# A change to a kernel

A Trainium2 kernel in raw Bass. Each change is traced through the code before it is run; then its result is given, and at the end why.

## The inputs

The reference program's inputs, by name, type and shape:

~~~text
x: float32 [8, 224, 512]
ctx_1024: float32 [8, 750, 512]
fside_1xSxS2_0: float32 [1, 224, 750]
mask_BxS2_bk0: bool [8, 750]
L0_xattn_in_proj_w: float32 [1536, 512]
L0_xattn_in_proj_b: float32 [1536]
L0_xattn_out_proj_w: float32 [512, 512]
L0_xattn_out_proj_b: float32 [512]
L0_ffn_prototypes: float32 [32, 512]
L0_ffn_B: float32 [32, 16, 512]
L0_ffn_A: float32 [32, 512, 16]
L0_ffn_bias: float32 [32, 512]
L0_ffn_temp: float32 []
~~~

## The kernel

This version passes the check below. Parts that the changes do not touch are left out, as marked.

~~~python
import itertools
import numpy as np
from contextlib import ExitStack
import concourse.bass as bass
from concourse import mybir
F32 = mybir.dt.float32
F32R = mybir.dt.float32r
U8 = mybir.dt.uint8
ALU = mybir.AluOpType
ACT = mybir.ActivationFunctionType
AX = mybir.AxisListType
P = 128
B, T, E = 8, 224, 512
S = 750
H, D = 16, 32
NP, RK = 32, 16
KT = E // P
HG = P // D
NG = H // HG
TC = 2
TW = T // TC
# ... lines 22 to 30 left out
def apart(eng, passed):
    eng.sem_inc(passed, 1)
def layer_norm_stats(nc, eng, x, stats, mv, veps, sem, n, passed):
    apart(eng, passed)
# ... lines 35 to 37 left out
    apart(eng, passed)
# ... lines 39 to 41 left out
    return nc.vector.tensor_scalar(veps[:, :], mv[:, :, 1], EPS, None, ALU.add)
def rsqrt_refined(nc, eng, sd, veps, r, t, sem, n):
# ... lines 44 to 49 left out
    nc.vector.tensor_scalar(t[:, 2, :], t[:, 1, :], -0.5, 1.5, ALU.mult, ALU.add).then_inc(sem, 1)
# ... lines 51 to 53 left out
def cut(tensor, at, shape):
    flat = tensor[:, :, :].rearrange("p a b -> p (a b)")
    return flat[0:shape[0], at:at + shape[1] * shape[2]].rearrange("p (a b) -> p a b", a=shape[1])
HC = 376
HALF_AT = (0, S - HC)
K_AT = (0, 2)
UNITS = B * UB
BT = ST // 2
NSC = 3
NPB = 3
CHUNKS_AT = (20, 23, 26, 29, UB + 1, UB + 2, UB + 3, UB + 9, UB + 10, UB + 13, UB + 17, UB + 18)
# ... lines 65 to 73 stand in the diff
KEY_TILES = [(KEYS, i) for i in range(2 * NG)]
VALUE_TILES = [(VALUES, s) for s in range(ST)]
QUERY_TILES = [(QUERIES, j) for j in range(NG // 2)]
FIRST_TILES = KEY_TILES + QUERY_TILES + VALUE_TILES
NEXT_TILES = [tile for half in range(2) for pair in itertools.zip_longest(
# ... lines 79 to 99 left out
    last = UB
# ... lines 101 to 124 left out
class Shared:
    def __init__(self, nc, ctx):
        def sb(name, shape, dt=F32):
            return ctx.enter_context(nc.sbuf_tensor(name, shape, dt))
        self.ident = sb("ident", [P, P])
        self.w_hi = [sb(f"w_hi{j}", [P, KT, E], F32R) for j in range(3)]
        self.w_lo = [sb(f"w_lo{j}", [P, KT, E], F32R) for j in range(3)]
        self.ctx_raw = sb("ctx_raw", [P, KT, HC])
        self.kq_parts = sb("kq_parts", [P, 1, 4 * HC + 4 * T])
        self.at_in = cut(self.kq_parts, 0, [P, NG, T])
        self.x_res = cut(self.kq_parts, NG * T, [TW, TC, E])
# ... lines 136 to 145 stand in the diff
        self.at_hi_ready = ctx.enter_context(nc.semaphore("at_hi_ready"))
        self.at_ready = ctx.enter_context(nc.semaphore("at_ready"))
        self.xb_ready = ctx.enter_context(nc.semaphore("xb_ready"))
        self.o_ready = ctx.enter_context(nc.semaphore("o_ready"))
# ... lines 150 to 158 stand in the diff
    apart(eng, passed)
# ... lines 160 to 169 stand in the diff
        def sb(name, shape, dt=F32):
            return ctx.enter_context(nc.sbuf_tensor(name, shape, dt))
        def sem(name):
            return ctx.enter_context(nc.semaphore(name))
        def ps(name, shape):
            return ctx.enter_context(nc.psum_tensor(name, shape, F32))
        ident, w_hi, w_lo, ctx_raw = sh.ident, sh.w_hi, sh.w_lo, sh.ctx_raw
        xt_hi, xt_lo = sh.at_hi, sh.at_lo
# ... lines 178 to 186 stand in the diff
        neg_bias = sb("neg_bias", [TW, TC, S])
        score_sb = sb("score_sb", [P, NSC, S])
        scores = score_sb[0:TW, :, :]
        probs_sb = [sb(f"probs_sb{p}", [P, HG * ST, TW]) for p in range(NPB)]
        w_stage = [cut(probs_sb[p], 0, [P, KT, E]) for p in (2, 0, 1)]
        ctx_raw_b = cut(v_sb[0], 0, [P, KT, HC])
        wf_stage = [cut(ctx_raw, r * E, [P, 1, E])[:, 0, :] for r in range(2)]
        mask_u8 = sb("mask_u8", [B, S], U8)
        mask_f = cut(score_sb, 0, [B, 1, S])
        k_hi = [cut(sh.kq_parts, r * HC, [P, 1, HC])[:, 0, :].bitcast(F32R) for r in range(2)]
        k_lo = [cut(sh.kq_parts, (2 + r) * HC, [P, 1, HC])[:, 0, :].bitcast(F32R) for r in range(2)]
        k_hi += [cut(v_sb[1], 2 * j * HC, [P, 1, HC])[:, 0, :].bitcast(F32R) for j in range(2)]
        k_lo += [cut(v_sb[1], (2 * j + 1) * HC, [P, 1, HC])[:, 0, :].bitcast(F32R) for j in range(2)]
        q_hi = [cut(sh.kq_parts, 4 * HC, [P, 2, T]).bitcast(F32R), cut(v_sb[1], 4 * HC, [P, 2, T]).bitcast(F32R)]
        q_lo = [cut(sh.kq_parts, 4 * HC + 2 * T, [P, 2, T]).bitcast(F32R), cut(v_sb[1], 4 * HC + 2 * T, [P, 2, T]).bitcast(F32R)]
        x_in = sh.xb
# ... lines 203 to 215 left out
        rsum_t = sb("rsum_t", [P, T])
        attn = [sb(f"attn{p}", [P, T]) for p in range(2)]
# ... lines 218 to 220 left out
        acc = [ps(f"acc{j}", [P, 512]) for j in range(2)]
# ... lines 222 to 252 left out
        xt_ps_ready = sem("xt_ps_ready")
# ... lines 254 to 278 left out
        passed = sem("passed2")
# ... lines 280 to 282 left out
        def _(eng):
# ... lines 284 to 327 left out
            def store_attn(n):
                b, g = divmod(n, NG)
                eng.wait_ge(attn_ready, n + 1)
                eng.dma_start(attn_t[b, g * P:(g + 1) * P, :], attn[n % 2][:, :]).then_inc(attn_stored[n % 2], 16)
            for k in range(KT):
                eng.dma_start(w_stage[1][:, k, :], w_in_t[k * P:(k + 1) * P, E:2 * E]).then_inc(wk_loaded[k], 16)
                eng.dma_start(ctx_raw[:, k, :], ctx_t[0, k * P:(k + 1) * P, 0:HC]).then_inc(ctx0_loaded[0][k], 16)
# ... lines 335 to 344 left out
            eng.dma_start(bv_row[:, :], bv.partition_broadcast(SW)).then_inc(bv_loaded, 16)
# ... lines 346 to 355 left out
            eng.wait_ge(xt_ps_ready, TC)
# ... lines 357 to 364 left out
            eng.dma_start(sh.bo_row[:, :], b_out.partition_broadcast(TW)).then_inc(sh.bo_loaded, 16)
            eng.wait_ge(ctx_ready[0], KT * 2)
            load_half(1, 1)
            for w in range(UNITS + 4):
# ... lines 369 to 375 left out
                if b < B - 2:
# ... lines 377 to 382 left out
                    if u == 16:
                        eng.wait_ge(xt_ps_ready, TC * (b + 2))
                        load_x(b + 2)
                if b == B - 1 and u in ATTENDED_AT:
                    n = ATTENDED_AT[u]
                    if n == 0:
                        for r in range(2):
                            eng.wait_ge(k_stored[r], 32 * (2 + NG * (B - 1)))
# ... lines 391 to 400 stand in the diff
            eng.wait_ge(ident_zero, 1)
            eng.affine_select(out=ident[:, :], in_=ident[:, :], compare_op=ALU.not_equal, fill=1.0,
                              base=0, pattern=[[-1, P]], channel_multiplier=1).then_inc(ident_ready, 1)
            def split(b, f, k):
# ... lines 405 to 408 left out
                eng.tensor_scalar(ctx_hi[f][:, k, :], src, 1.0, 0.0, ALU.mult, ALU.add).then_inc(ctx_hi_done[f], 1)
                eng.wait_ge(ctx_hi_done[f], KT * b + k + 1)
                eng.tensor_tensor(ctx_lo[f][:, k, :], src, ctx_hi[f][:, k, :].bitcast(F32), ALU.subtract)\
# ... lines 412 to 424 left out
            def split_weights(i):
                j, k = divmod(i, KT)
                eng.wait_ge(wf_loaded[i % 2], 16 * (i // 2 + 1))
                eng.tensor_scalar(w_hi[j][:, k, :], wf_stage[i % 2], 1.0, 0.0, ALU.mult, ALU.add)\
                   .then_inc(wf_hi_done, 1)
                eng.wait_ge(wf_hi_done, i + 1)
                eng.tensor_tensor(w_lo[j][:, k, :], wf_stage[i % 2], w_hi[j][:, k, :].bitcast(F32), ALU.subtract)\
# ... lines 432 to 438 left out
            eng.tensor_scalar(mask_f[:, 0, :], mask_u8[:, :], MASKED, 0.0, ALU.mult, ALU.add).then_inc(mask_ready, 1)
# ... lines 440 to 442 left out
            for w in range(UNITS):
# ... lines 444 to 466 left out
                if b == B - 1 and u in SPLITS_AT:
                    n = SPLITS_AT[u]
                    if n < 2:
                        eng.wait_ge(acc_ready, NT * B)
                    else:
                        eng.wait_ge(sh.o_ready, TC * (n - 1))
                    split_attended(eng, sh, at_part[n % 2], sh.at_loaded, n + 1, n, passed)
                if b == B - 1 and u in BIASES_AT:
# ... lines 475 to 484 stand in the diff
        def _(eng):
            def high_tile(b, n):
                kind, i = tiles_of(b)[n]
                src = acc[n % 2]
# ... lines 489 to 496 left out
                if kind == QUERIES:
# ... lines 498 to 501 left out
                    for m in range(2):
                        g = 2 * i + m
                        nc.scalar.activation(q_hi[r][:, m, :], src[:, m * T:(m + 1) * T], ACT.Identity,
                                             bias=nbq[:, g:g + 1]).then_inc(q_hi_ready, 1)
            def high_x(b, c, src):
                if b and c == 0:
                    eng.wait_ge(acc_ready, NT * (b - 1) + NT)
                eng.wait_ge(xt_ps_ready, TC * b + c + 1)
                nc.scalar.activation(xt_hi[:, :, c * TW:(c + 1) * TW],
                                     src[:, 0:KT * TW].rearrange("p (k t) -> p k t", k=KT),
                                     ACT.Copy).then_inc(xt_hi_ready, 1)
# ... lines 513 to 517 left out
            def copy(w):
# ... lines 519 to 522 left out
                nc.scalar.activation(probs_sb[q % NPB][0:SW, h * ST + BT:(h + 1) * ST, :],
                                     prob_ps[1][0:SW, 0:BT * TW].rearrange("p (s t) -> p s t", s=BT),
                                     ACT.Copy).then_inc(prob_copied[1], 1)
            def sums_out(n):
                eng.wait_ge(out_ready, n + 1)
                nc.scalar.activation(rsum_t[:, :], out_ps[:, 256:256 + T], ACT.Copy).then_inc(rsum_t_ready, 1)
            def high_queries(k):
                eng.wait_ge(wq_loaded[k], 16)
                nc.scalar.activation(w_hi[0][:, k, :], w_stage[0][:, k, :], ACT.Copy, scale=-SCALE)\
                    .then_inc(wq_hi_ready, 1)
            def high_values(k):
                eng.wait_ge(wv_loaded[k], 16)
                nc.scalar.activation(w_hi[2][:, k, :], w_stage[2][:, k, :], ACT.Copy).then_inc(wv_hi_ready, 1)
            for k in range(KT):
                eng.wait_ge(wk_loaded[k], 16)
                nc.scalar.activation(w_hi[1][:, k, :], w_stage[1][:, k, :], ACT.Copy).then_inc(wk_hi_ready, 1)
                eng.wait_ge(ctx0_loaded[0][k], 16)
                nc.scalar.activation(ctx_hi[0][:, k, :], ctx_raw[:, k, :], ACT.Copy).then_inc(ctx_hi_done[0], 1)
            eng.wait_ge(bias_col_loaded, 16)
            for n in range(NT):
# ... lines 543 to 548 left out
                if n < 2:
                    for k in range(2 * n, 2 * n + 2):
                        eng.wait_ge(ctx0_loaded[1][k], 16)
                        nc.scalar.activation(ctx_hi[1][:, k, :], ctx_raw_b[:, k, :], ACT.Copy)\
# ... lines 553 to 582 left out
        def _(eng):
            def low_tile(b, n):
                kind, i = tiles_of(b)[n]
                src = acc[n % 2]
                if kind == KEYS:
# ... lines 588 to 590 left out
                    nc.vector.scalar_tensor_tensor(
                        k_lo[r][:, 0:SH[f]], src[:, 0:SH[f]], bias_col[:, NG + g:NG + g + 1],
                        k_hi[r][:, 0:SH[f]].bitcast(F32), ALU.add, ALU.subtract).then_inc(k_ready, 1)
                elif kind == VALUES:
# ... lines 595 to 601 left out
                    nc.vector.tensor_tensor(v_sb[b % 2][0:SW, i, :], src[0:SW, :], bv_row[:, :], ALU.add)\
                        .then_inc(v_ready, 1)
                else:
                    r, before = query_staging(b, i)
                    eng.wait_ge(q_hi_ready, NG * b + 2 * i + 2)
                    for m in range(2):
                        g = 2 * i + m
                        last = nc.vector.scalar_tensor_tensor(
                            q_lo[r][:, m, :], src[:, m * T:(m + 1) * T], nbq[:, g:g + 1],
                            q_hi[r][:, m, :].bitcast(F32), ALU.add, ALU.subtract)
                    last.then_inc(q_ready, 1)
            def low_x(b, c, src):
                eng.wait_ge(xt_hi_ready, TC * b + c + 1)
                nc.vector.tensor_tensor(xt_lo[:, :, c * TW:(c + 1) * TW],
                                        src[:, 0:KT * TW].rearrange("p (k t) -> p k t", k=KT),
                                        xt_hi[:, :, c * TW:(c + 1) * TW].bitcast(F32), ALU.subtract)\
# ... lines 618 to 621 left out
            def x_variance(b):
                eng.wait_ge(stat_step, 2 * TC * b + TC)
                for c in range(TC):
                    nc.vector.bn_aggr(mv[:, c, :], stats[:, c, :]).then_inc(stat_step, 1)
                eng.wait_ge(stat_step, 2 * TC * (b + 1))
                nc.vector.tensor_scalar(veps[:, :], mv[:, :, 1], EPS, None, ALU.add).then_inc(veps_ready, 1)
            def residual(b, c):
                if c == 0:
# ... lines 630 to 636 stand in the diff
                nc.vector.bn_stats(stats[:, c, :], sh.x1_first[:, c, :]).then_inc(stat_step, 1)
            def normalise_rows():
                eng.wait_ge(newton_step, 4 * B + 4)
                eng.wait_ge(wf_lo_done, len(w_dram) * KT)
                for c in range(TC):
                    last = nc.vector.tensor_scalar(sh.y2[:, c, :], sh.x1_first[:, c, :], mv[:, c, 0:1],
                                                   nwt[:, 3, c:c + 1], ALU.subtract, ALU.mult)
                last.then_inc(sh.y2_ready, 1)
            def newton(b):
# ... lines 646 to 650 left out
                nc.vector.tensor_scalar(nwt[:, 2, :], nwt[:, 1, :], -0.5, 1.5, ALU.mult, ALU.add)\
# ... lines 652 to 654 left out
            def normalise(b, c):
                eng.wait_ge(newton_step, 4 * b + 4)
                nc.vector.tensor_scalar(x_in[:, c, :], x_in[:, c, :], mv[:, c, 0:1], nwt[:, 3, c:c + 1],
                                        ALU.subtract, ALU.mult).then_inc(xn_ready, 1)
            def low_queries(k):
                eng.wait_ge(wq_hi_ready, k + 1)
                nc.vector.scalar_tensor_tensor(w_lo[0][:, k, :], w_stage[0][:, k, :], -SCALE,
                                               w_hi[0][:, k, :].bitcast(F32), ALU.mult, ALU.subtract)\
                    .then_inc(wq_ready, 1)
            def low_values(k):
                eng.wait_ge(wv_hi_ready, k + 1)
                nc.vector.tensor_tensor(w_lo[2][:, k, :], w_stage[2][:, k, :], w_hi[2][:, k, :].bitcast(F32),
                                        ALU.subtract).then_inc(wv_ready, 1)
# ... lines 668 to 671 left out
            def add(w):
# ... lines 673 to 676 left out
                nc.vector.tensor_tensor_reduce(
                    out=scores[:, w % NSC, :], in0=score_ps[:, at:at + S], in1=neg_bias[:, w // HG % TC, :],
                    scale=1.0, scalar=FMAX, op0=ALU.add, op1=ALU.min,
# ... lines 680 to 694 left out
            def output(n):
                eng.wait_ge(rsum_t_ready, n + 1)
                eng.wait_ge(attn_stored[n % 2], 1 + 16 * (n // 2))
                nc.vector.tensor_tensor(attn[n % 2][:, :], out_ps[:, 0:T], rsum_t[:, :], ALU.mult)\
# ... lines 699 to 702 left out
            for k in range(KT):
                eng.wait_ge(wk_hi_ready, k + 1)
                nc.vector.tensor_tensor(w_lo[1][:, k, :], w_stage[1][:, k, :], w_hi[1][:, k, :].bitcast(F32),
                                        ALU.subtract).then_inc(wk_ready, 1)
                eng.wait_ge(ctx_hi_done[0], k + 1)
                nc.vector.tensor_tensor(ctx_lo[0][:, k, :], ctx_raw[:, k, :], ctx_hi[0][:, k, :].bitcast(F32),
                                        ALU.subtract).then_inc(ctx_ready[0], 1)
# ... lines 710 to 712 left out
            for n in range(NT):
# ... lines 714 to 718 left out
                if n == NT - 1:
# ... lines 720 to 722 left out
                    add(0)
                    add(1)
                low_tile(0, n)
                if n < 2:
                    for k in range(2 * n, 2 * n + 2):
                        eng.wait_ge(ctx_hi_done[1], k + 1)
                        nc.vector.tensor_tensor(ctx_lo[1][:, k, :], ctx_raw_b[:, k, :],
# ... lines 730 to 792 left out
        def _(eng):
# ... lines 794 to 842 left out
            def project_out(n, m0, m1):
                for m in range(m0, m1):
                    c, r = divmod(m, 3 * NG)
                    k, (a, d) = r // 3, PASSES[r % 3]
                    if m == 0:
                        eng.wait_ge(sh.at_ready, n + 1)
                    if r == 0:
                        if n == 0:
                            kind, count = tile_count(NT * B - TC + c)
                            eng.wait_ge(evacuated[kind], count)
                        else:
                            eng.wait_ge(sh.x1_ready, TC * (n - 1) + c + 1)
                    last = nc.tensor.matmul(acc[c][0:TW, :], at_part[n % 2][a][:, k, c * TW:(c + 1) * TW],
                                            w_part[d][0][:, k, :], start=(r == 0), stop=(r == 3 * NG - 1))
                    if r == 3 * NG - 1:
                        last.then_inc(sh.o_ready, 1)
            def turn_x(b, c, dst):
# ... lines 860 to 863 left out
                last.then_inc(xt_ps_ready, 1)
# ... lines 865 to 881 left out
            def turn(w, j):
# ... lines 883 to 886 left out
                for s in range(BT):
                    last = nc.tensor.transpose(prob_ps[j][0:SW, s * TW:(s + 1) * TW],
                                               scores[:, w % NSC, (BT * j + s) * SW:(BT * j + s + 1) * SW],
                                               ident[0:TW, 0:TW])
# ... lines 891 to 905 left out
            def turn_sums(n):
                eng.wait_ge(rsum_wide_ready, n + 1)
                for c in range(TC):
                    last = nc.tensor.transpose(out_ps[:, 256 + c * TW:256 + (c + 1) * TW],
                                               rsum_wide[:, c, :, :].rearrange("t r d -> t (r d)"),
                                               ident[0:TW, 0:TW])
# ... lines 912 to 924 left out
            for w in range(UNITS + 2):
# ... lines 926 to 941 left out
                for n, step in out:
                    project_out(n, step, step + 2)
# ... lines 944 to 946 left out
                for n, step in out:
                    project_out(n, step + 2, step + 4)
# ... lines 949 to 951 left out
def finish(nc, x, attn_t, protos, protos_t, f_bias, temp, out, sh):
    with ExitStack() as ctx:
        def sb(name, shape, dt=F32):
            return ctx.enter_context(nc.sbuf_tensor(name, shape, dt))
        def sem(name):
            return ctx.enter_context(nc.semaphore(name))
        def ps(name, shape):
            return ctx.enter_context(nc.psum_tensor(name, shape, F32))
        PM = P // RK
        MT = NP // PM
        pt_stage = sb("pt_stage", [P, KT, NP])
        pt_hi = sb("pt_hi", [P, KT, NP], F32R)
        pt_lo = sb("pt_lo", [P, KT, NP], F32R)
        protos_sb = sb("protos_sb", [NP, E])
        squares = sb("squares", [TW, E])
        proto_squares = sb("proto_squares", [NP, E])
        p2 = sb("p2", [NP, 1])
        bst_raw = sb("bst_raw", [P, E])
        bst_hi = sb("bst_hi", [P, E], F32R)
        bst = sb("bst", [P, E], F32R)
        temp_col = sb("temp_col", [TW, 1])
        t_neg = sb("t_neg", [TW, 1])
# ... lines 974 to 980 stand in the diff
        yt_hi = sb("yt_hi", [P, KT, T], F32R)
        yt_lo = sb("yt_lo", [P, KT, T], F32R)
        stats = sb("stats2", [TW, TC, 6])
        mv = sb("mv2", [TW, TC, 2])
# ... lines 985 to 989 left out
        dot = sb("dot", [NP, T])
        d2 = sb("d2", [TW, TC, NP])
        dist = sb("dist", [TW, TC, NP])
        near = sb("near", [TW, TC, NP])
# ... lines 994 to 1000 left out
        pick = sb("pick", [TW, 2, TC, NP])
        route = sb("route", [TW, TC, NP])
        route_st = sb("route_st", [TW, TC, 4, NP], F32R)
        route_wide = sb("route_wide", [TW, TC, NP, RK])
        route_t = sb("route_t", [P, T], F32R)
        h_sb = sb("h_sb", [P, MT, T])
        gated = sb("gated", [P, MT, T])
        g_hi = sb("g_hi", [P, MT, T], F32R)
        g_lo = sb("g_lo", [P, MT, T], F32R)
        y_out = [sb(f"y_out{c}", [TW, E]) for c in range(TC)]
        big = [ps(f"big{c}", [P, 512]) for c in range(TC)]
        tr = [ps(f"tr{c}", [P, 512]) for c in range(TC)]
        dot_ps = ps("dot_ps", [P, 512])
        route_ps = ps("route_ps", [P, 512])
        h_ps = [ps(f"h_ps{j}", [P, 512]) for j in range(2)]
# ... lines 1016 to 1022 stand in the diff
        p2_ready = sem("p2_ready")
        passed = sem("passed3")
        at_more_loaded = sem("at_more_loaded")
        xr_more_loaded = sem("xr_more_loaded")
        iota_ready = sem("iota_ready")
        o_ready, x1_ready, y2_ready = sh.o_ready, sh.x1_ready, sh.y2_ready
        ln_step = sem("ln_step3")
        veps_ready = sem("veps_ready3")
        sd_ready = sem("sd_ready3")
        x2_ready = sem("x2_ready")
        yt_ps_ready = sem("yt_ps_ready")
        yt_hi_ready = sem("yt_hi_ready")
# ... lines 1035 to 1044 left out
        route_st_ready = sem("route_st_ready")
# ... lines 1046 to 1062 left out
        block = ctx.enter_context(nc.Block())
        @block.sync
        def _(eng):
            for started in (*y_stored,):
                eng.sem_inc(started, 1)
            def store(b):
                for c in range(TC):
                    eng.wait_ge(y_ready, 1 + TC * b + c + 1)
# ... lines 1071 to 1079 stand in the diff
                eng.wait_ge(y_stored[c], 1 + 16 * B)
        @block.gpsimd
        def _(eng):
# ... lines 1083 to 1099 stand in the diff
        def _(eng):
            for started in (wide_ready, g_hi_ready, x2_ready):
                eng.sem_inc(started, 1)
            def deviation(b):
                eng.wait_ge(veps_ready, b)
                nc.scalar.activation(sd[:, :], veps[:, :], ACT.Sqrt).then_inc(sd_ready, 1)
            def norm(b):
                eng.wait_ge(y2_ready, b + 1)
                for c in range(TC):
                    eng.wait_ge(yt_ps_ready, TC * b + c + 1)
                    nc.scalar.activation(yt_hi[:, :, c * TW:(c + 1) * TW],
                                         tr[c][:, 0:KT * TW].rearrange("p (k t) -> p k t", k=KT),
                                         ACT.Copy).then_inc(yt_hi_ready, 1)
# ... lines 1113 to 1116 left out
            def copy_h(b, j):
                eng.wait_ge(h_ps_ready, 2 * b + j + 1)
                nc.scalar.activation(h_sb[:, 2 * j:2 * j + 2, :],
                                     h_ps[j][:, 0:2 * T].rearrange("p (m t) -> p m t", m=2),
                                     ACT.Copy).then_inc(h_ready, 1)
# ... lines 1122 to 1127 left out
            def widen_route(b):
                eng.wait_ge(route_ready, b + 1)
                nc.scalar.activation(route_wide[:, :, :, :],
                                     route[:, :, :].unsqueeze(3).broadcast_to([TW, TC, NP, RK]),
                                     ACT.Copy).then_inc(wide_ready, 1)
            def route_turned(b):
                eng.wait_ge(route_ps_ready, 1 + b + 1)
                nc.scalar.activation(route_t[:, :], route_ps[:, 0:T], ACT.Copy).then_inc(route_t_ready, 1)
            def experts(b):
                eng.wait_ge(gated_ready, b + 1)
                nc.scalar.activation(g_hi[:, :, :], gated[:, :, :], ACT.Copy).then_inc(g_hi_ready, 1)
            norm(0)
            eng.wait_ge(pt_loaded, 16)
            nc.scalar.activation(pt_hi[:, :, :], pt_stage[:, :, :], ACT.Copy).then_inc(small_step, 1)
            eng.wait_ge(protos_loaded, 16)
            nc.scalar.activation(proto_squares[:, :], protos_sb[:, :], ACT.Square, accum_out=p2[:, :])\
# ... lines 1144 to 1157 stand in the diff
                route_turned(b)
                experts(b)
                if b + 2 < B:
                    deviation(b + 2)
# ... lines 1162 to 1168 left out
                widen_route(b + 1)
# ... lines 1170 to 1172 left out
            for c in range(TC):
# ... lines 1174 to 1176 left out
                nc.scalar.activation(g_hi[:, :, c * TW:(c + 1) * TW], gated[:, :, c * TW:(c + 1) * TW], ACT.Copy)\
# ... lines 1178 to 1180 left out
        def _(eng):
            for started in (y_ready,):
                eng.sem_inc(started, 1)
            def small_first():
# ... lines 1185 to 1199 stand in the diff
                nc.vector.tensor_tensor(t_abs[:, :], temp_col[:, :], t_neg[:, :], ALU.max).then_inc(small_step, 1)
# ... lines 1201 to 1211 stand in the diff
            def norm(b):
                eng.wait_ge(x1_ready, TC * (b + 1))
                layer_norm_stats(nc, eng, x1_of(b), stats, mv, veps, ln_step, 9 * (b - 1), passed)\
                    .then_inc(veps_ready, 1)
            def normalise(b):
# ... lines 1217 to 1219 left out
                for c in range(TC):
                    last = nc.vector.tensor_scalar(y2[:, c, :], x1_of(b)[:, c, :], mv[:, c, 0:1],
                                                   nwt[:, 3, c:c + 1], ALU.subtract, ALU.mult)
                last.then_inc(y2_ready, 1)
            def yt_low(b):
                for c in range(TC):
                    eng.wait_ge(yt_hi_ready, TC * b + c + 1)
                    nc.vector.tensor_tensor(yt_lo[:, :, c * TW:(c + 1) * TW],
                                            tr[c][:, 0:KT * TW].rearrange("p (k t) -> p k t", k=KT),
                                            yt_hi[:, :, c * TW:(c + 1) * TW].bitcast(F32), ALU.subtract)\
                        .then_inc(yt_ready, 1)
            def routing_dot(b):
                eng.wait_ge(dot_ps_ready, b + 1)
                nc.vector.tensor_scalar(dot[:, :], dot_ps[0:NP, 0:T], -2.0, p2[:, 0:1], ALU.mult, ALU.add)\
                    .then_inc(dot_ready, 1)
            def routing(b):
                n = TOPS * b
                eng.wait_ge(dot_t_ready, b + 1)
                eng.wait_ge(x2_ready, 1 + TC * (b + 1))
                for c in range(TC):
                    last = nc.vector.tensor_scalar(d2[:, c, :], dot_ps[0:TW, 256 + c * NP:256 + (c + 1) * NP],
                                                   x2[:, c:c + 1], 0.0, ALU.add, ALU.max)
                last.then_inc(d2_ready, 1)
                eng.wait_ge(dist_ready, b + 1)
                nc.vector.tensor_scalar(near[:, :, :], dist[:, :, :], -1.0, None, ALU.mult).then_inc(top_step, 1)
                eng.wait_ge(top_step, n + 1)
                apart(eng, passed)
                for c in range(TC):
                    nc.vector.max(top[:, c, :], near[:, c, :]).then_inc(top_step, 1)
                eng.wait_ge(top_step, n + 3)
                nc.vector.tensor_tensor(gap[:, :], top[:, :, 1], top[:, :, 0], ALU.subtract).then_inc(gap_ready, 1)
                for c in range(TC):
                    nc.vector.max_index(top_at[:, c, :], top[:, c, :], near[:, c, :]).then_inc(top_step, 1)
                eng.wait_ge(top_step, n + 5)
                nc.vector.tensor_copy(top_f[:, :, :], top_at[:, :, 0:2]).then_inc(top_step, 1)
            def routing_weights(b):
                n = TOPS * b
                eng.wait_ge(ez_ready, b + 1)
                nc.vector.tensor_scalar(ez1[:, :], ez[:, :], 1.0, None, ALU.add).then_inc(top_step, 1)
                eng.wait_ge(top_step, n + 7)
                nc.vector.reciprocal(wt[:, 0, :], ez1[:, :]).then_inc(top_step, 1)
                eng.wait_ge(top_step, n + 8)
                nc.vector.tensor_tensor(wt[:, 1, :], wt[:, 0, :], ez[:, :], ALU.mult).then_inc(top_step, 1)
                eng.wait_ge(top_step, n + 9)
                for j in range(2):
                    for c in range(TC):
                        last = nc.vector.tensor_scalar(pick[:, j, c, :], iota[:, :], top_f[:, c, j:j + 1],
                                                       wt[:, j, c:c + 1], ALU.is_equal, ALU.mult)
                last.then_inc(top_step, 1)
                eng.wait_ge(top_step, n + 10)
                eng.wait_ge(wide_ready, 1 + b)
                nc.vector.tensor_tensor(route[:, :, :], pick[:, 0, :, :], pick[:, 1, :, :], ALU.add)\
                    .then_inc(route_ready, 1)
                eng.wait_ge(route_ready, b + 1)
                eng.wait_ge(route_ps_ready, 1 + b)
                two = [TW, TC, 2, NP]
                nc.vector.tensor_copy(route_st[:, :, 0:2, :], route[:, :, :].unsqueeze(2).broadcast_to(two))\
                    .then_inc(route_st_ready, 1)
                eng.wait_ge(route_st_ready, 2 * b + 1)
                nc.vector.tensor_tensor(route_st[:, :, 2:4, :], route[:, :, :].unsqueeze(2).broadcast_to(two),
                                        route_st[:, :, 0:2, :].bitcast(F32), ALU.subtract)\
                    .then_inc(route_st_ready, 1)
            def gate(b):
                eng.wait_ge(h_ready, 2 * b + 2)
                eng.wait_ge(g_hi_ready, 1 + b)
                for c in range(TC):
                    eng.wait_ge(wide_ps_ready, TC * b + c + 1)
                    last = nc.vector.tensor_tensor(gated[:, :, c * TW:(c + 1) * TW],
                                                   big[c][:, 0:MT * TW].rearrange("p (m t) -> p m t", m=MT),
                                                   h_sb[:, :, c * TW:(c + 1) * TW], ALU.mult)
                last.then_inc(gated_ready, 1)
            def gated_low(b):
                eng.wait_ge(g_hi_ready, 1 + b + 1)
                nc.vector.tensor_tensor(g_lo[:, :, :], gated[:, :, :], g_hi[:, :, :].bitcast(F32), ALU.subtract)\
                    .then_inc(g_ready, 1)
            def result(b, c):
                eng.wait_ge(y_ps_ready, TC * b + c + 1)
                eng.wait_ge(y_stored[c], 1 + 16 * b)
                nc.vector.tensor_tensor(y_out[c][:, :], h_ps[c][0:TW, :], x1_of(b)[:, c, :], ALU.add)\
                    .then_inc(y_ready, 1)
            def tail_gate(c):
                eng.wait_ge(h_ready, 2 * LAST + 2)
                eng.wait_ge(wide_ps_ready, TC * LAST + c + 1)
                nc.vector.tensor_tensor(gated[:, :, c * TW:(c + 1) * TW],
                                        big[c][:, 0:MT * TW].rearrange("p (m t) -> p m t", m=MT),
                                        h_sb[:, :, c * TW:(c + 1) * TW], ALU.mult).then_inc(tail_gated, 1)
            def tail_low(c):
                eng.wait_ge(tail_g_hi, c + 1)
                nc.vector.tensor_tensor(g_lo[:, :, c * TW:(c + 1) * TW], gated[:, :, c * TW:(c + 1) * TW],
                                        g_hi[:, :, c * TW:(c + 1) * TW].bitcast(F32), ALU.subtract)\
# ... lines 1310 to 1326 stand in the diff
                if b:
                    result(b - 1, 1)
                gate(b)
                routing_dot(b + 1)
# ... lines 1331 to 1335 left out
                routing(b + 1)
# ... lines 1337 to 1340 left out
                routing_weights(b + 1)
# ... lines 1342 to 1352 left out
        def _(eng):
            for started in (route_ps_ready,):
                eng.sem_inc(started, 1)
            def three_passes(out_ap, left, right, tiles, first=True, last=True):
                n = 0
                for k in range(tiles):
                    for a, c in ((0, 0), (0, 1), (1, 0)):
                        ins = nc.tensor.matmul(out_ap, left(a, k), right(c, k), start=(first and n == 0),
                                               stop=(last and n == 3 * tiles - 1))
                        n += 1
                return ins
            def w_of(j):
                return lambda a, k: (w_hi, w_lo)[a][j][:, k, :]
            def project_out(b, c):
                if c == 0:
                    eng.wait_ge(at_ready, b + 1)
                if b > EARLY:
# ... lines 1370 to 1376 stand in the diff
                for c in range(TC):
                    for k in range(KT):
                        last = nc.tensor.transpose(tr[c][:, k * TW:(k + 1) * TW], y2[:, c, k * P:(k + 1) * P],
                                                   ident[0:TW, 0:TW])
                    last.then_inc(yt_ps_ready, 1)
            def distances(b):
                eng.wait_ge(yt_ready, TC * (b + 1))
                three_passes(dot_ps[0:NP, 0:T], lambda a, k: (pt_hi, pt_lo)[a][:, k, :],
                             lambda c, k: (yt_hi, yt_lo)[c][:, k, :], KT).then_inc(dot_ps_ready, 1)
            def down(b, j, m):
# ... lines 1387 to 1392 left out
                last = three_passes(h_ps[j][:, m * T:(m + 1) * T],
                                    lambda a, k: (w_hi, w_lo)[a][1][:, k, tile * P:(tile + 1) * P],
# ... lines 1395 to 1397 left out
            def transpose_dot(b):
                eng.wait_ge(dot_ready, b + 1)
                apart(eng, passed)
                for c in range(TC):
                    last = nc.tensor.transpose(dot_ps[0:TW, 256 + c * NP:256 + (c + 1) * NP],
                                               dot[:, c * TW:(c + 1) * TW], ident[0:NP, 0:NP])
                last.then_inc(dot_t_ready, 1)
            def transpose_routes(b):
                eng.wait_ge(wide_ready, 1 + b + 1)
                for c in range(TC):
                    if b < LAST:
                        eng.wait_ge(x1_ready, TC * min(b + EARLY + 1, LAST) + c + 1)
                    else:
                        eng.wait_ge(gated_ready, LAST)
                    for m in range(MT):
                        last = nc.tensor.transpose(
                            big[c][:, m * TW:(m + 1) * TW],
                            route_wide[:, c, m * PM:(m + 1) * PM, :].rearrange("t n r -> t (n r)"),
                            ident[0:TW, 0:TW])
                    last.then_inc(wide_ps_ready, 1)
                eng.wait_ge(route_st_ready, 2 * b + 2)
                for c in range(TC):
                    last = nc.tensor.transpose(route_ps[:, c * TW:(c + 1) * TW],
                                               route_st[:, c, :, :].rearrange("t r n -> t (r n)").bitcast(F32),
                                               ident[0:TW, 0:TW])
                last.then_inc(route_ps_ready, 1)
            def up(b, c, m0=0, m1=MT):
# ... lines 1425 to 1431 left out
                three_passes(h_ps[c][0:TW, :],
                             lambda a, k: (g_hi, g_lo)[a][:, m0 + k, c * TW:(c + 1) * TW],
                             lambda a, k: (w_hi, w_lo)[a][2][:, m0 + k, :], m1 - m0, first=(m0 == 0), last=False)
                if m1 == MT:
                    eng.wait_ge(route_t_ready, b + 1)
                    nc.tensor.matmul(h_ps[c][0:TW, :], route_t[:, c * TW:(c + 1) * TW], bst[:, :],
                                     start=False, stop=True).then_inc(y_ps_ready, 1)
            transpose_y(0)
            for c in range(TC):
                project_out(EARLY, c)
            eng.wait_ge(pt_ready, 1)
# ... lines 1443 to 1455 stand in the diff
                distances(b + 1)
                if ahead < B:
                    project_out(ahead, 0)
                    transpose_dot(b + 1)
                    project_out(ahead, 1)
# ... lines 1461 to 1477 left out
def build(nc, x, ctx_t, bias, mask, w_in_t, b_in, bv, w_out_t, b_out, protos, protos_t, fb_t, fa_t, f_bias, temp,
          out):
    scratch = {
        "q": nc.dram_tensor("q_parts", [B, 2, E, T], F32, kind="Internal").ap(),
        "k": nc.dram_tensor("k_parts", [B, 2, E, S], F32, kind="Internal").ap(),
        "v": nc.dram_tensor("v_all", [B, NG, SW, ST, P], F32, kind="Internal").ap(),
        "mask": nc.dram_tensor("mask_rows", [B, S], F32, kind="Internal").ap(),
    }
    attn_t = nc.dram_tensor("attn_t", [B, E, T], F32, kind="Internal").ap()
    with ExitStack() as ctx:
        sh = Shared(nc, ctx)
        weave(nc, x, ctx_t, bias, mask, w_in_t, b_in, bv, b_out, scratch, attn_t, (w_out_t, fb_t, fa_t), sh)
        finish(nc, x, attn_t, protos, protos_t, f_bias, temp, out, sh)
def kernel(**inputs):
# ... lines 1492 to 1495 left out
    laid = {
        "x": inputs["x"],
        "ctx_t": inputs["ctx_1024"].transpose(0, 2, 1),
        "bias": inputs["fside_1xSxS2_0"].reshape(T, S),
        "mask": inputs["mask_BxS2_bk0"],
        "w_in_t": w_in.T,
        "b_in": b_in.reshape(3 * KT, P).T,
        "bv": b_in[2 * E:],
        "w_out_t": inputs["L0_xattn_out_proj_w"].T,
        "b_out": inputs["L0_xattn_out_proj_b"],
        "protos": inputs["L0_ffn_prototypes"],
        "protos_t": inputs["L0_ffn_prototypes"].T,
        "fb_t": fb.reshape(NP * RK, E).T,
        "fa_t": fa.transpose(0, 2, 1).reshape(NP * RK, E),
        "f_bias": inputs["L0_ffn_bias"],
        "temp": inputs["L0_ffn_temp"].reshape(1),
# ... lines 1512 to 1518 left out
    out = nc.dram_tensor("out", (B, T, E), F32, kind="ExternalOutput").ap()
# ... lines 1520 to 1522 left out
~~~

## The check

Each version is built for the chip and then run in the instruction-level simulator with its race detector on. The run must end, and the outputs must be finite and agree with the reference within bounds. A version can fail by a data race, a semaphore race, a deadlock, NaN or inf, wrong values, a read of memory that it has not written, or a refusal by the build. The simulator fills memory that was never written with NaN and refuses most reads of bytes that still belong to an earlier tile. The race detector takes semaphore waits and drains, with what follows from them, as order. Queue order serves between TensorE's matmuls and transposes, except in the row-tile case below; on another engine it does not order a compute instruction's write after an earlier compute instruction's read, whatever the distance. It also counts as data races, when nothing orders them, two engines on one PSUM bank and 32-partition quadrant, reads included; two matmuls from different row tiles of one tiling mode into one bank and quadrant; and two Pool instructions in which different Q7 cores both read or both write the same 16 partitions, the cores being counted from each operand's start partition. A wait on an engine's compute instruction covers its earlier compute instructions. Most reads of SBUF or PSUM bytes last written under another tensor's name are refused, padding included.

## Change 1, to the kernel above

~~~diff
--- before.py
+++ after.py
@@ -65,9 +65,10 @@
 EARLY = 3
 OUT_AT = (8, 15, 22)
 OUT_UNITS = tuple(tuple(u for u in range(first, first + 7) if u % UG != 1)[0:6] for first in OUT_AT)
-SPLITS_AT = {5: 0, 11: 1, 19: 2, 26: 3}
-BIASES_AT = {7: 0, 15: 1, 22: 2, 29: 3}
-ATTENDED_AT = {2: 0, 9: 1, 17: 2, 24: 3}
+SPLITS_AT = {5: 0, 11: 1, 19: 2, 24: 3, 29: 4}
+BIASES_AT = {7: 0, 13: 1, 20: 2, 26: 3}
+ROWS_AT = {2: 0, 9: 1, 17: 2, 24: 3, 31: 4}
+ATTENDED_AT = {2: 0, 9: 1, 17: 2, 22: 3, 27: 4}
 MASKED = 2.0 ** 127
 BIAS_MAX = 2.0 ** 126
 KEYS, VALUES, QUERIES = "keys", "values", "queries"
@@ -136,10 +137,15 @@
         self.y2 = cut(self.ctx_raw, 0, [TW, TC, E])
         self.v_first = sb("v_first", [P, ST, E])
         self.x1_first = cut(self.v_first, 0, [TW, EARLY * TC, E])
+        self.ctx_hi_first = sb("ctx_hi_first", [P, KT, HC], F32R)
+        self.ctx_lo_first = sb("ctx_lo_first", [P, KT, HC], F32R)
         self.at_hi = sb("at_hi", [P, KT, T], F32R)
         self.at_lo = sb("at_lo", [P, KT, T], F32R)
         self.bo_row = sb("bo_row", [TW, E])
         self.xb = sb("xb", [TW, TC, E])
+        self.at_part = [(cut(self.ctx_hi_first, 0, [P, KT, T]), cut(self.ctx_lo_first, 0, [P, KT, T])),
+                        (self.at_hi, self.at_lo)]
+        self.xbs = [self.xb, self.x_res]
         self.at_loaded = ctx.enter_context(nc.semaphore("at_loaded"))
         self.xr_loaded = ctx.enter_context(nc.semaphore("xr_loaded"))
         self.bo_loaded = ctx.enter_context(nc.semaphore("bo_loaded"))
@@ -150,9 +156,10 @@
         self.x1_ready = ctx.enter_context(nc.semaphore("x1_ready"))
         self.y2_ready = ctx.enter_context(nc.semaphore("y2_ready"))
         self.attn_stored = [ctx.enter_context(nc.semaphore(f"attn_stored{p}")) for p in range(2)]
-def load_attended(eng, sh, x, attn_t, b, at_loaded, xr_loaded):
+def load_attended(eng, sh, attn_t, b, at_loaded):
     eng.dma_start(sh.at_in, attn_t[b].rearrange("(g p) t -> p g t", p=P)).then_inc(at_loaded, 16)
-    eng.dma_start(sh.x_res, x[b].rearrange("(c t) e -> t c e", c=TC)).then_inc(xr_loaded, 16)
+def load_rows(eng, xb, x, b, xr_loaded):
+    eng.dma_start(xb[:, :, :], x[b].rearrange("(c t) e -> t c e", c=TC)).then_inc(xr_loaded, 16)
 def split_attended(eng, sh, part, at_loaded, loads, b, passed):
     hi, lo = part
     eng.wait_ge(at_loaded, 16 * loads)
@@ -160,10 +167,10 @@
     eng.tensor_scalar(hi[:, :, :], sh.at_in, 1.0, 0.0, ALU.mult, ALU.add).then_inc(sh.at_hi_ready, 1)
     eng.wait_ge(sh.at_hi_ready, b + 1)
     eng.tensor_tensor(lo[:, :, :], sh.at_in, hi[:, :, :].bitcast(F32), ALU.subtract).then_inc(sh.at_ready, 1)
-def add_output_bias(eng, sh, xr_loaded, loads):
+def add_output_bias(eng, sh, xb, xr_loaded, loads):
     eng.wait_ge(xr_loaded, 16 * loads)
     for c in range(TC):
-        last = eng.tensor_tensor(sh.xb[:, c, :], sh.x_res[:, c, :], sh.bo_row[:, :], ALU.add)
+        last = eng.tensor_tensor(xb[:, c, :], xb[:, c, :], sh.bo_row[:, :], ALU.add)
     last.then_inc(sh.xb_ready, 1)
 def weave(nc, x, ctx_t, bias, mask, w_in_t, b_in, bv, b_out, scratch, attn_t, w_dram, sh):
     with ExitStack() as ctx:
@@ -178,9 +185,9 @@
         attn_stored = sh.attn_stored
         NBLK = 3
         MROW = NBLK * D
-        ctx_hi = [sb(f"ctx_hi{f}", [P, KT, HC], F32R) for f in range(2)]
-        ctx_lo = [sb(f"ctx_lo{f}", [P, KT, HC], F32R) for f in range(2)]
-        at_part = [(cut(ctx_hi[0], 0, [P, KT, T]), cut(ctx_lo[0], 0, [P, KT, T])), (sh.at_hi, sh.at_lo)]
+        ctx_hi = [sh.ctx_hi_first, sb("ctx_hi_second", [P, KT, HC], F32R)]
+        ctx_lo = [sh.ctx_lo_first, sb("ctx_lo_second", [P, KT, HC], F32R)]
+        at_part = sh.at_part
         k_st = [sb(f"k_st{p}", [MROW + 1, HG, S], F32R) for p in range(2)]
         q_st = [sb(f"q_st{p}", [MROW + 1, HG, T], F32R) for p in range(2)]
         v_sb = [sh.v_first, sb("v_second", [P, ST, E])]
@@ -391,10 +398,16 @@
                         eng.wait_ge(q_stored[0], 32 * (1 + 2 * (B - 1)))
                     else:
                         eng.wait_ge(sh.at_ready, n)
-                        eng.wait_ge(sh.xb_ready, n)
                     for p in range(2):
                         eng.wait_ge(attn_stored[p], 1 + 32 * (n + 1))
-                    load_attended(eng, sh, x, attn_t, n, sh.at_loaded, sh.xr_loaded)
+                    load_attended(eng, sh, attn_t, n, sh.at_loaded)
+                if b == B - 1 and u in ROWS_AT:
+                    n = ROWS_AT[u]
+                    if n == 0:
+                        eng.wait_ge(xt_ps_ready, TC * B)
+                    if n >= 2:
+                        eng.wait_ge(sh.x1_ready, TC * (n - 1))
+                    load_rows(eng, sh.xbs[n % 2], x, n, sh.xr_loaded)
         @block.gpsimd
         def _(eng):
             eng.memset(ident[:, :], 0.0).then_inc(ident_zero, 1)
@@ -475,10 +488,7 @@
                     n = BIASES_AT[u]
                     if n == 0:
                         eng.wait_ge(sh.bo_loaded, 16)
-                        eng.wait_ge(xt_ps_ready, TC * B)
-                    else:
-                        eng.wait_ge(sh.x1_ready, TC * n)
-                    add_output_bias(eng, sh, sh.xr_loaded, n + 1)
+                    add_output_bias(eng, sh, sh.xbs[n % 2], sh.xr_loaded, n + 1)
             root(B)
             widen(B * NG - 1)
         @block.scalar
@@ -630,7 +640,7 @@
                     eng.wait_ge(sh.xb_ready, b + 1)
                     eng.wait_ge(weigh_done, NG * (B - 1))
                 eng.wait_ge(sh.o_ready, TC * b + c + 1)
-                nc.vector.tensor_tensor(sh.x1_first[:, TC * b + c, :], acc[c][0:TW, :], sh.xb[:, c, :], ALU.add)\
+                nc.vector.tensor_tensor(sh.x1_first[:, TC * b + c, :], acc[c][0:TW, :], sh.xbs[b % 2][:, c, :], ALU.add)\
                     .then_inc(sh.x1_ready, 1)
             def row_stats(c):
                 eng.wait_ge(sh.x1_ready, c + 1)
@@ -974,7 +984,7 @@
         t_abs = sb("t_abs", [TW, 1])
         inv_t = sb("inv_t", [TW, 1])
         iota = sb("iota", [TW, NP])
-        ident, w_hi, w_lo, at_hi, at_lo, xb = sh.ident, sh.w_hi, sh.w_lo, sh.at_hi, sh.at_lo, sh.xb
+        ident, w_hi, w_lo, at_part, xbs = sh.ident, sh.w_hi, sh.w_lo, sh.at_part, sh.xbs
         at_ready, xb_ready = sh.at_ready, sh.xb_ready
         x1 = sb("x1", [TW, B - EARLY, TC, E])
         y2 = sh.y2
@@ -1016,7 +1026,9 @@
         pt_loaded = sem("pt_loaded")
         protos_loaded = sem("protos_loaded")
         small_loaded = sem("small_loaded")
+        temp_loaded = sem("temp_loaded")
         bst_ready = sem("bst_ready")
+        bst_split = sem("bst_split")
         small_step = sem("small_step")
         small_ready = sem("small_ready")
         pt_ready = sem("pt_ready")
@@ -1071,9 +1083,9 @@
                     eng.dma_start(out[b, c * TW:(c + 1) * TW, :], y_out[c][:, :]).then_inc(y_stored[c], 16)
             eng.dma_start(pt_stage[:, :, :], protos_t.rearrange("(k p) n -> p k n", p=P)).then_inc(pt_loaded, 16)
             eng.dma_start(protos_sb[:, :], protos).then_inc(protos_loaded, 16)
+            eng.dma_start(temp_col[:, :], temp.partition_broadcast(TW)).then_inc(temp_loaded, 16)
             for r in range(4):
                 eng.dma_start(bst_raw[r * NP:(r + 1) * NP, :], f_bias).then_inc(small_loaded, 16)
-            eng.dma_start(temp_col[:, :], temp.partition_broadcast(TW)).then_inc(small_loaded, 16)
             for b in range(B):
                 store(b)
             for c in range(TC):
@@ -1083,17 +1095,20 @@
             eng.iota(iota[:, :], [[1, NP]], 0, 0, allow_small_or_imprecise_dtypes=True).then_inc(iota_ready, 1)
             def load(b):
                 eng.wait_ge(at_ready, b)
-                eng.wait_ge(xb_ready, b)
-                load_attended(eng, sh, x, attn_t, b, at_more_loaded, xr_more_loaded)
+                load_attended(eng, sh, attn_t, b, at_more_loaded)
+                eng.wait_ge(x1_ready, TC * (b - 1))
+                load_rows(eng, xbs[b % 2], x, b, xr_more_loaded)
             def split(b):
-                eng.wait_ge(o_ready, TC * b)
+                eng.wait_ge(o_ready, TC * (b - 1))
                 eng.wait_ge(y2_ready, b - EARLY)
-                split_attended(eng, sh, (at_hi, at_lo), at_more_loaded, b - EARLY, b, passed)
-                eng.wait_ge(x1_ready, TC * b)
-                add_output_bias(eng, sh, xr_more_loaded, b - EARLY)
+                if b == EARLY + 2:
+                    eng.wait_ge(route_st_ready, 2)
+                split_attended(eng, sh, at_part[b % 2], at_more_loaded, b - EARLY - 1, b, passed)
+                add_output_bias(eng, sh, xbs[b % 2], xr_more_loaded, b - EARLY - 1)
+            add_output_bias(eng, sh, xbs[(EARLY + 1) % 2], sh.xr_loaded, EARLY + 2)
             for p in range(2):
                 eng.wait_ge(sh.attn_stored[p], 1 + 16 * B * NG // 2)
-            for b in range(EARLY + 1, B):
+            for b in range(EARLY + 2, B):
                 load(b)
                 split(b)
         @block.scalar
@@ -1144,14 +1159,14 @@
                 .then_inc(p2_ready, 1)
             eng.wait_ge(p2_ready, 1)
             deviation(1)
-            eng.wait_ge(small_loaded, 16 * 5)
-            nc.scalar.activation(bst_hi[:, :], bst_raw[:, :], ACT.Copy).then_inc(bst_ready, 1)
             distance_root(0)
             eng.wait_ge(small_ready, 1)
             second_weight(0)
+            eng.wait_ge(small_loaded, 16 * 4)
+            nc.scalar.activation(bst_hi[:, :], bst_raw[:, :], ACT.Copy).then_inc(bst_ready, 1)
+            widen_route(0)
             copy_h(0, 0)
             copy_h(0, 1)
-            widen_route(0)
             norm(1)
             for b in range(LAST):
                 projecting = b + EARLY + 2 < B
@@ -1185,15 +1200,8 @@
                 eng.wait_ge(small_step, 1)
                 nc.vector.tensor_tensor(pt_lo[:, :, :], pt_stage[:, :, :], pt_hi[:, :, :].bitcast(F32), ALU.subtract)\
                     .then_inc(pt_ready, 1)
-            def small_later():
-                eng.wait_ge(bst_ready, 1)
-                for r in range(4):
-                    rows = slice(r * NP, (r + 1) * NP)
-                    if r % 2 == 0:
-                        nc.vector.tensor_copy(bst[rows, :], bst_hi[rows, :].bitcast(F32))
-                    else:
-                        nc.vector.tensor_tensor(bst[rows, :], bst_raw[rows, :], bst_hi[rows, :].bitcast(F32),
-                                                ALU.subtract)
+            def temperature():
+                eng.wait_ge(temp_loaded, 16)
                 nc.vector.tensor_scalar(t_neg[:, :], temp_col[:, :], -1.0, 0.1, ALU.mult, ALU.max)\
                     .then_inc(small_step, 1)
                 eng.wait_ge(small_step, 2)
@@ -1201,11 +1209,21 @@
                 eng.wait_ge(small_step, 3)
                 nc.vector.reciprocal(inv_t[:, :], t_abs[:, :]).then_inc(small_ready, 1)
                 eng.wait_ge(iota_ready, 1)
+            def expert_bias():
+                eng.wait_ge(bst_ready, 1)
+                for r in range(4):
+                    rows = slice(r * NP, (r + 1) * NP)
+                    if r % 2 == 0:
+                        last = nc.vector.tensor_copy(bst[rows, :], bst_hi[rows, :].bitcast(F32))
+                    else:
+                        last = nc.vector.tensor_tensor(bst[rows, :], bst_raw[rows, :], bst_hi[rows, :].bitcast(F32),
+                                                       ALU.subtract)
+                last.then_inc(bst_split, 1)
             def residual(b, c):
                 if c == 0:
                     eng.wait_ge(xb_ready, b + 1)
                 eng.wait_ge(o_ready, TC * b + c + 1)
-                nc.vector.tensor_tensor(x1_of(b)[:, c, :], big[c][0:TW, :], xb[:, c, :], ALU.add)\
+                nc.vector.tensor_tensor(x1_of(b)[:, c, :], big[c][0:TW, :], xbs[b % 2][:, c, :], ALU.add)\
                     .then_inc(x1_ready, 1)
             def x1_of(b):
                 return sh.x1_first[:, TC * b:TC * (b + 1), :] if b < EARLY else x1[:, b - EARLY, :, :]
@@ -1310,17 +1328,18 @@
                     .then_inc(tail_g, 1)
             yt_low(0)
             small_first()
+            temperature()
             norm(1)
             residual(EARLY, 0)
             residual(EARLY, 1)
             eng.wait_ge(p2_ready, 1)
             routing_dot(0)
+            routing(0)
             normalise(1)
-            small_later()
-            routing(0)
             residual(EARLY + 1, 0)
+            routing_weights(0)
             residual(EARLY + 1, 1)
-            routing_weights(0)
+            expert_bias()
             yt_low(1)
             for b in range(LAST):
                 ahead = b + EARLY + 2
@@ -1370,7 +1389,7 @@
                     eng.wait_ge(x1_ready, TC * (b - 1) + c + 1)
                 if b > EARLY + 1:
                     eng.wait_ge(gated_ready, b - EARLY - 1)
-                three_passes(big[c][0:TW, :], lambda a, k: (at_hi, at_lo)[a][:, k, c * TW:(c + 1) * TW], w_of(0), NG)\
+                three_passes(big[c][0:TW, :], lambda a, k: at_part[b % 2][a][:, k, c * TW:(c + 1) * TW], w_of(0), NG)\
                     .then_inc(o_ready, 1)
             def transpose_y(b):
                 eng.wait_ge(y2_ready, b + 1)
@@ -1443,13 +1462,13 @@
             distances(0)
             down(0, 0, 0)
             transpose_dot(0)
-            for c in range(TC):
-                project_out(EARLY + 1, c)
+            project_out(EARLY + 1, 0)
             down(0, 0, 1)
+            project_out(EARLY + 1, 1)
             down(0, 1, 0)
             down(0, 1, 1)
             transpose_y(1)
-            eng.wait_ge(small_ready, 1)
+            eng.wait_ge(bst_split, 1)
             for b in range(LAST):
                 ahead = b + EARLY + 2
                 transpose_routes(b)
~~~

### Trace

1. Hunks in order.
- Constants: SPLITS_AT and ATTENDED_AT gain n=4, BIASES_AT moves earlier, ROWS_AT is new.
- Shared: `ctx_hi_first` and `ctx_lo_first` move here; `at_part` and `xbs = [xb, x_res]` are new.
- `load_attended` loses the row DMA and its `xr_loaded` increment; `load_rows` takes both.
- `add_output_bias` now works in place on `xb`.
- Weave aliases `ctx_hi[0]`, `ctx_lo[0]` and `at_part` to the shared tensors.
- Sync: `eng.wait_ge(sh.xb_ready, n)` goes, and a ROWS_AT branch comes.
- Gpsimd: the `xt_ps_ready` and `x1_ready` waits leave the bias step.
- Weave residual reads `xbs[b % 2]`.
- Finish: `temp_loaded` and `bst_split` are new; loads and splits start at EARLY+2=5; the temperature and expert-bias work is separated and reordered on Scalar, Vector and TensorE.

2. Space. Does moving the two context tensors into Shared overflow anything? Weave held them already. Finish gains 2·4·376·4 = 12032 bytes. Shared comes to about 100 KiB and the printed finish tensors to about 65 KiB, far from 208 KiB. No space fault shows.

3. Names and bytes. `x_res` is elements 896 to 1920 of `kq_parts`, over the key low parts and `q_hi[0]`. The first row load there is n=1 at u=9. Sync has by then passed the u=2 waits `k_stored[r], 32 * (2 + NG * (B - 1))` and `q_stored[0]`, so those bytes are free. The views share the name `kq_parts`, and a DMA fills them before `add_output_bias` reads them. The views of `ctx_hi_first` likewise keep one name, written by the split before TensorE reads them.

4. `sh.xb` at n=0. It is also `x_in`. The branch has `eng.wait_ge(xt_ps_ready, TC * B)`, so the last batch's transposes have finished reading it. `load_x(b + 2)` at u=16 waits for TC·(b+2), so batch B-1 is due to be turned well before u=2 of that batch. No cycle shows here.

5. Split buffers. n=2 and n=4 use `at_part[0]`. The n=4 split waits `o_ready` ≥ TC·3 = 6, which is projections 0, 1 and 2 complete. n=3 waits 4, covering projection 1, the last user of `at_part[1]`. In finish b=5 waits 8, covering projection 3; b=7 waits 12, covering projection 5. The buffers hold.

6. `at_in` and `at_loaded`. Load n waits `at_ready` ≥ n, and split n-1 itself waited `at_loaded` ≥ 16·n before raising `at_ready`. Each load is therefore known complete before the next is issued, so an `at_loaded` wait cannot be met by a later load.

7. Row buffer reuse. n=2 waits `x1_ready` ≥ 2, n=3 waits 4, n=4 waits 6. In each case the residual that read the same half, n-2, is complete. Data in `xbs` is guarded for overwriting.

8. `xr_loaded`: is load n complete before load n+1 is issued? All five loads add 16 to this one semaphore. Before the change, load n+1 waited `xb_ready` ≥ n+1, and the Pool bias that raised it had waited `xr_loaded` ≥ 16·(n+1). That wait is removed.
   - n=0 is issued at u=2 into `xb`. Bias 0 stands at Pool u=7 and waits `xr_loaded` ≥ 16.
   - n=1 at u=9 has no wait in its own branch, since n<2 and n≠0. The ATTENDED branch just above it waits `at_ready` ≥ 1 and old `attn_stored` counts. `at_ready` reaches 1 at split 0, Pool u=5, which stands before bias 0 at u=7 and waits only `at_loaded`, accumulator state and its own `at_hi_ready` on printed lines.
   - So load 1 may be issued while load 0 is in flight and before bias 0's wait has been met.

9. Could queue order on Sync close this? The Trainium skill's DMA page says completion is not FIFO per issuing engine, and that two DMAs in flight on one semaphore can satisfy an early threshold with a mix of their 16 part-increments. Value 16 may be, say, 12 from load 0 and 4 from load 1, with rows of `xb` still missing. Sync lines 369 to 375 are left out; a `store_attn` there waits on `attn_ready`, for groups finished earlier. With the loop running to UNITS+4, nothing printed ties it to Pool's u=7 bias before u=9.

10. Later pairs, same question.
   - Load 2 at u=17: `x1_ready` ≥ 2 proves bias 0, and `at_ready` ≥ 2 proves split 1 at u=11. Bias 1 stands at u=13 and waits 32; neither wait proves it.
   - Load 3 at u=24: `x1_ready` ≥ 4 proves bias 1; `at_ready` ≥ 3, from u=22, proves split 2 at u=19. Bias 2 at u=20 is unproven.
   - Load 4 at u=31: `x1_ready` ≥ 6 proves bias 2; `at_ready` ≥ 4 proves split 3 at u=24. Bias 3 at u=26, waiting 64, is unproven.

   Every adjacent pair is open; the alternating buffers protect bytes, while the counter has no alternation.

11. Finish loads. `xr_more_loaded` is waited by `add_output_bias` on the same Pool queue before the next `load(b)`, so one load is in flight at a time. The bias for image 4 waits 16·5 = 80, the full total of `xr_loaded`, which no mixture can fake.

12. Finish order. Vector `routing(0)` needs `dot_t_ready`, from TensorE after `down(0, 0, 0)`, and `dist_ready` from Scalar. Then `residual(4, 0)` needs `project_out(4, 0)`, whose `x1_ready` ≥ 7 comes from residual 3, already issued. `routing_weights(0)` raises `route_ready` before `expert_bias`; Scalar writes `bst_hi` before `widen_route(0)`. No cycle appears on the printed lines.

13. Small operands. `temp_col` is read after `temp_loaded` ≥ 16; `bst_raw` after 64, the sum of four loads. TensorE waits `bst_split`, raised on the last Vector write, and that covers the earlier three. Each `bst` slice starts its inputs on the same 32-row quadrant. In-place addition on Pool keeps legal SBUF operands.

14. Weighing. The build, the space and the buffers look sound. The fault is the shared counter: bias 0's wait on `xr_loaded` ≥ 16 can be met by increments of load 1, first at u=7 against u=9, and the pattern repeats for biases 1 to 3. An order-based detector should report it whatever the simulated timing; a data race on the rows is the same cause seen second. The forecast is a semaphore race on `xr_loaded`.

Verdict before the run: it fails with a semaphore race (chance of passing: 8 in 100).

### Result

The version failed with a semaphore race.

~~~text
SemaphoreRace: SP (I-727) increments semaphore 101:xr_loaded from 16 to 32 and is not ordered after Pool (I-1165)'s wait for it >= 16, which can be met by SP (I-711) (incremented it to 16) and also by this update: on hardware the wait may pass after either.
~~~

## Trying a fix

Step 8 found it: SP I-711 and I-727 are row loads 0 and 1, and Pool I-1165 is bias 0's wait for `xr_loaded` >= 16. Each load must follow the preceding bias. Restoring `xb_ready` in `ROWS_AT` closes step 10's pairs too, leaving attended loads free.

~~~diff
--- before.py
+++ after.py
@@ -408,4 +408,5 @@
                     if n >= 2:
                         eng.wait_ge(sh.x1_ready, TC * (n - 1))
+                    eng.wait_ge(sh.xb_ready, n)
                     load_rows(eng, sh.xbs[n % 2], x, n, sh.xr_loaded)
         @block.gpsimd
~~~

`xb_ready` >= n follows bias n-1's wait for 16·n, so load n's increment is ordered after it for n = 1 to 4. Biases 0 to 3 stand at u = 7, 13, 20 and 26, ahead of the loads at 9, 17, 24 and 31, so a cycle is unlikely. No space or count changes. The remaining risk is a second fault in the reordered finish, whose waits are partly left out. Chance of passing: 82 in 100.

The patched version passed the check.

The pass confirms that the restored `eng.wait_ge(sh.xb_ready, n)` removes the race, with no other fault behind it in the check; the patched version was not run on a chip. It cures the fault with more order than the counter needs: row load n now waits until bias n-1 has finished its addition in the other buffer, so that overlap is given up. The try says that each load must follow the preceding bias; order after that bias's wait, or after the increments of load n-1, is enough. The attended loads are also not wholly free: attended load n does not wait for bias n-1, but for n of 2 and more it stands behind row load n-1 on Sync, and so behind that load's wait for bias n-2. No run tested biases 1 to 3 alone. The finish loads need no such wait.

## Why change 1 failed

The message gives the rule: an increment that a wait did not count must not be able to meet it. It is safe when ordered after the wait, or after the increments that the wait counted. Before the change, `eng.wait_ge(sh.xb_ready, n)` ahead of load n gave the first kind of order, since bias n-1 raises `xb_ready` only after its own wait on `xr_loaded`.

A chip would be exposed: the Trainium skill's DMA page says that two DMAs in flight on one semaphore can fill an early threshold with a mix of engine increments, leaving rows of `xb` missing when bias 0 reads them. Not run on a chip.

The trace in hindsight. The forecast of a semaphore race on `xr_loaded` was right. Step 8 decided it, and step 9 gave the hardware mechanism. Step 9 rested partly on Sync lines left out; the message confirms that they supply no order for the pair it names. It names only that pair, so step 10's pairs for biases 1 to 3 remain likely on the printed waits, not run separately. Steps 5 to 7 and 11 to 13 fit the patched version's pass, which keeps the lines they trace.

To carry over. When a change removes a wait so that DMA loads can run ahead into alternating buffers, check that load n+1's issue is still ordered after the consumer's wait on load n, or after load n's own increments; if it is ordered after neither, one shared completion semaphore no longer suffices.
